# Start-up reordering, grouped aggregate adds, and moving the between-layer row copy from the Vector to the Scalar engine

A Trainium2 kernel in raw Bass, reviewed for correctness before it was run.

## The reference

~~~python
import numpy as np
import jax
import jax.numpy as jnp
def _softmax(x, axis=-1):
    return jax.nn.softmax(x, axis=axis)
def _gelu(x):
    return jax.nn.gelu(x, approximate=True)
def _silu(x):
    return jax.nn.silu(x)
def _sigmoid(x):
    return jax.nn.sigmoid(x)
def _layernorm(x, axis=-1, eps=1e-05):
    m = jnp.mean(x, axis=axis, keepdims=True)
    v = jnp.var(x, axis=axis, keepdims=True)
    return (x - m) / jnp.sqrt(v + eps)
def _scatter_add(tgt, idx, src, axis=0):
    return tgt.at[idx].add(src)
def _segment_sum(src, seg, n):
    return jax.ops.segment_sum(src, seg, n)
kernel_name = 'mk_gnn_preln_d1_gnn_r8_5a7bb6'
def setup_inputs(seed: int=0):
    np.random.seed(seed)
    _w = jnp.asarray
    def _rec_inputs():
        import jax
        import jax.numpy as jnp
        _gk = jax.random.key(seed)
        x = 0.0001712 + 1 * jax.random.normal(jax.random.fold_in(_gk, 1), (12500, 16), jnp.float32)
        src = jax.random.randint(jax.random.fold_in(_gk, 2), (400000,), 0, 12500, jnp.int32)
        dst = jax.random.randint(jax.random.fold_in(_gk, 3), (400000,), 0, 12500, jnp.int32)
        _o = jnp.argsort(dst, stable=True)
        src = src[_o]
        dst = dst[_o]
        edge_attr_8 = 0.000714719 + 1.00021 * jax.random.normal(jax.random.fold_in(_gk, 11), (400000, 8), jnp.float32)
        return (x, src, dst, edge_attr_8)
    x, src, dst, edge_attr_8 = _rec_inputs()
    def _L0_gnn_setup():
        import jax, jax.numpy as jnp
        import numpy as np
        N_NODES = 6250
        N_EDGES = 50000
        D = 16
        E_FEAT = 8
        N_LAYERS = 3
        BN_EPS = 1e-05
        def _nnconv(x, src, dst, edge_attr, ew, eb, rw, rb):
            W = (edge_attr @ ew + eb).reshape(edge_attr.shape[0], x.shape[1], rw.shape[1])
            xj = x[src]
            msg = jnp.einsum('ei,eio->eo', xj, W)
            agg = jax.ops.segment_sum(msg, dst, num_segments=x.shape[0])
            return agg + x @ rw + rb
        def _batchnorm(x, gamma, beta):
            mean = jnp.mean(x, axis=0)
            var = jnp.mean(jnp.square(x - mean), axis=0)
            return (x - mean) * jax.lax.rsqrt(var + BN_EPS) * gamma + beta
        key = jax.random.key(seed)
        ks = jax.random.split(key, 12)
        x = jax.random.normal(ks[0], (N_NODES, D), dtype=jnp.float32)
        edge_index = jax.random.randint(ks[1], (2, N_EDGES), 0, N_NODES, dtype=jnp.int64)
        edge_attr = jax.random.normal(ks[2], (N_EDGES, E_FEAT), dtype=jnp.float32)
        s = 0.1
        edge_w = jax.random.normal(ks[3], (N_LAYERS, E_FEAT, D * D), dtype=jnp.float32) * s
        edge_b = jax.random.normal(ks[4], (N_LAYERS, D * D), dtype=jnp.float32) * s
        root_w = jax.random.normal(ks[5], (N_LAYERS, D, D), dtype=jnp.float32) * s
        root_b = jax.random.normal(ks[6], (N_LAYERS, D), dtype=jnp.float32) * s
        bn_gamma = jnp.ones((N_LAYERS - 1, D), dtype=jnp.float32)
        bn_beta = jnp.zeros((N_LAYERS - 1, D), dtype=jnp.float32)
        pred_w = jax.random.normal(ks[7], (D, D), dtype=jnp.float32) * s
        pred_b = jax.random.normal(ks[8], (D,), dtype=jnp.float32) * s
        return {'x': x, 'edge_index': edge_index, 'edge_attr': edge_attr, 'edge_w': edge_w, 'edge_b': edge_b, 'root_w': root_w, 'root_b': root_b, 'bn_gamma': bn_gamma, 'bn_beta': bn_beta, 'pred_w': pred_w, 'pred_b': pred_b}
    _L0_gnn_all = _L0_gnn_setup()
    _L0_gnn_in = {k: v for k, v in _L0_gnn_all.items() if k in ('edge_w', 'edge_b', 'root_w', 'root_b', 'bn_gamma', 'bn_beta', 'pred_w', 'pred_b')}
    del _L0_gnn_all
    return {'x': x, 'src': src, 'dst': dst, 'edge_attr_8': edge_attr_8, 'L0_gnn_edge_w': _L0_gnn_in['edge_w'], 'L0_gnn_edge_b': _L0_gnn_in['edge_b'], 'L0_gnn_root_w': _L0_gnn_in['root_w'], 'L0_gnn_root_b': _L0_gnn_in['root_b'], 'L0_gnn_bn_gamma': _L0_gnn_in['bn_gamma'], 'L0_gnn_bn_beta': _L0_gnn_in['bn_beta'], 'L0_gnn_pred_w': _L0_gnn_in['pred_w'], 'L0_gnn_pred_b': _L0_gnn_in['pred_b']}
def reference(x, src, dst, edge_attr_8, L0_gnn_edge_w, L0_gnn_edge_b, L0_gnn_root_w, L0_gnn_root_b, L0_gnn_bn_gamma, L0_gnn_bn_beta, L0_gnn_pred_w, L0_gnn_pred_b):
    import jax
    import jax.numpy as jnp
    def _L0_gnn_ref(x, edge_index, edge_attr, edge_w, edge_b, root_w, root_b, bn_gamma, bn_beta, pred_w, pred_b):
        import jax, jax.numpy as jnp
        import numpy as np
        N_NODES = 6250
        N_EDGES = 50000
        D = 16
        E_FEAT = 8
        N_LAYERS = 3
        BN_EPS = 1e-05
        def _nnconv(x, src, dst, edge_attr, ew, eb, rw, rb):
            W = (edge_attr @ ew + eb).reshape(edge_attr.shape[0], x.shape[1], rw.shape[1])
            xj = x[src]
            msg = jnp.einsum('ei,eio->eo', xj, W)
            agg = jax.ops.segment_sum(msg, dst, num_segments=x.shape[0])
            return agg + x @ rw + rb
        def _batchnorm(x, gamma, beta):
            mean = jnp.mean(x, axis=0)
            var = jnp.mean(jnp.square(x - mean), axis=0)
            return (x - mean) * jax.lax.rsqrt(var + BN_EPS) * gamma + beta
        src, dst = (edge_index[0], edge_index[1])
        h = x
        for i in range(N_LAYERS - 1):
            h = _nnconv(h, src, dst, edge_attr, edge_w[i], edge_b[i], root_w[i], root_b[i])
            h = _batchnorm(h, bn_gamma[i], bn_beta[i])
            h = jax.nn.relu(h)
        h = _nnconv(h, src, dst, edge_attr, edge_w[-1], edge_b[-1], root_w[-1], root_b[-1])
        h = jax.nn.relu(h)
        return h @ pred_w + pred_b
    edge_index = jnp.stack([src, dst])
    h = jnp.maximum(_layernorm(x, axis=-1), 0.0)
    x = x + _L0_gnn_ref(h, edge_index, edge_attr_8, L0_gnn_edge_w, L0_gnn_edge_b, L0_gnn_root_w, L0_gnn_root_b, L0_gnn_bn_gamma, L0_gnn_bn_beta, L0_gnn_pred_w, L0_gnn_pred_b)
    return x
_drawn_inputs = setup_inputs
def setup_inputs(seed=0):
    import zlib
    import numpy as np
    out = dict(_drawn_inputs(seed))
    spreads = {'L0_gnn_bn_gamma': (1.0, 0.2), 'L0_gnn_bn_beta': (0.0, 0.1)}
    factors = {'L0_gnn_root_b': 7.314}
    for name, (base, spread) in spreads.items():
        noise = np.random.default_rng([zlib.crc32(name.encode()), seed]).standard_normal(out[name].shape)
        drawn = base * np.exp(spread * noise) if base else spread * noise
        out[name] = jnp.asarray(drawn.astype(out[name].dtype))
    for name, factor in factors.items():
        out[name] = (out[name] * factor).astype(out[name].dtype)
    return out
~~~

## The kernel before

This version passed the check below.

Parts that the change does not touch are left out, as marked.

~~~python
from contextlib import ExitStack
import concourse.bass as bass
from concourse import mybir
P = 128
ALU = mybir.AluOpType
ACT = mybir.ActivationFunctionType
AX_X = mybir.AxisListType.X
F32 = mybir.dt.float32
F32R = mybir.dt.float32r
I16 = mybir.dt.int16
I32 = mybir.dt.int32
U8 = mybir.dt.uint8
TILES = 25
PICKED = 9
FETCHED = TILES - PICKED
FOLD = 4
FOLD_BITS = 2
BANKS = 4
SLOTS = 5
PAIR = 2
CUT = 14
ROUNDS = 4
QUAD = 4
PARTS = (slice(0, 5), slice(5, 9))
HALF = 5
KEYS = 3
TURNS = 3
WIN = 112
NODE_P = 125
ROOM = 4
SUB = 4
EPS = 1e-5
CREDIT = SLOTS
def gnn_kernel(nc, x, src, dst, edge_attr, edge_w, edge_b, root_w, root_b, gamma, beta, pred_w, pred_b, out):
    N, D = x.shape
    E, F = edge_attr.shape
    L = edge_w.shape[0]
    FD = F * D
    GE = P * TILES
    G = E // GE
    BODIES = G // SLOTS
    PER = N // NODE_P
    CHUNKS = PER // SUB
    CN = NODE_P * SUB
    WINDOWS = -(-N // WIN)
    assert E == G * GE and G == BODIES * SLOTS and FD == P and D * (F + 1) <= 512
    assert N == NODE_P * PER and PER == CHUNKS * SUB and CHUNKS % SLOTS == 0 and CN <= 512
    FINE = -(-N // (P * FOLD))
    SELW = FINE * D
    assert SELW <= 512
    table = nc.dram_tensor("node_table", [N, D], F32, kind="Internal").ap()
    keys = nc.dram_tensor("edge_keys", [G * PICKED, P], I16, kind="Internal").ap()
# ... lines 53 to 60 left out
    with ExitStack() as ctx:
        def sb(name, shape, dt=F32):
            return ctx.enter_context(nc.sbuf_tensor(name, shape, dt))
        def ps(name, shape):
            return ctx.enter_context(nc.psum_tensor(name, shape, F32))
        def sem(name):
            return ctx.enter_context(nc.semaphore(name))
        idx = [sb(f"idx{u}", [P, FETCHED], I32) for u in range(SLOTS)]
        ea = [sb(f"ea{u}", [P, TILES, F]) for u in range(SLOTS)]
        WIDTH = D + FD
        CUTS, WHOLES = CUT * WIDTH, (TILES - CUT) * WIDTH
        ROUND = CUTS // ROUNDS
# ... lines 73 to 94 left out
        NODES = FOLD * SELW
# ... lines 96 to 100 left out
        GP = G * PICKED
        USED = max(PER * D, NODES)
# ... lines 103 to 164 left out
        QUADS = -(-G // QUAD)
# ... lines 166 to 169 left out
        Z_T = 2 * (D + FD)
# ... lines 171 to 175 left out
        WIDE = TILES * F
# ... lines 177 to 258 left out
        def bodies(eng):
            for b in range(BODIES):
                yield b, b == 0, b == BODIES - 1
        def node_chunks(eng, n0):
            for c in range(CHUNKS):
                yield c, c % SLOTS, n0 + c
        def quad_of(layer, g):
            return layer * QUADS + g // QUAD
        def ends_quad(g):
# ... lines 268 to 270 left out
        FAR = WINDOWS - 1
# ... lines 272 to 275 left out
        def _(sp):
# ... lines 277 to 285 left out
            def write_table(layer):
                sp.wait_ge(s_rows, layer + 1)
                sp.dma_start(table.rearrange("(p m) d -> p m d", m=PER), rows[:]).then_inc(s_table, 16)
                sp.wait_ge(s_table, layer * 16 + 16)
                sp.wait_ge(s_tail, layer + 1)
# ... lines 291 to 297 left out
            def load_far(layer):
                with sp.Fori(0, G) as g:
                    n = layer * G + g
                    sp.wait_ge(s_fgo, n + 1)
                    for cols, of_src, of_ea in ((cols_f, src_f, ea_f), (cols_p, src_p, ea_p)):
                        sp.dma_start(far_idx[:, cols], of_src[bass.ds(g, 1), :, :]
                                     .rearrange("g p j -> (g p) j")).then_inc(s_fload, 16)
                        sp.dma_start(far_ea[:, cols, :], of_ea[bass.ds(g, 1), :, :, :]
                                     .rearrange("g p j f -> (g p) j f")).then_inc(s_fload, 16)
            def load_edges(layer, b, u):
                sp.wait_ge(s_prod, layer * G + b * SLOTS + (u + 1))
                g = bass.ds(b * SLOTS + u, 1)
                sp.dma_start(idx[u][:], src_f[g, :, :].rearrange("g p j -> (g p) j")).then_inc(s_idx[u], 16)
                sp.dma_start(ea[u][:, cols_f, :], ea_f[g, :, :, :]
                             .rearrange("g p j f -> (g p) j f")).then_inc(s_idx[u], 16)
                sp.dma_start(ea[u][:, cols_p, :], ea_p[g, :, :, :]
                             .rearrange("g p j f -> (g p) j f")).then_inc(s_idx[u], 16)
            def load_keys(layer, b, u):
                sp.wait_ge(s_keyd, 16)
                sp.wait_ge(s_low, (layer * G + b * SLOTS) * 2 + (2 * u + 2 * CREDIT - 2))
                sp.dma_start(
                    key[u % KEYS][:].rearrange("p t e -> p (t e)"),
                    keys[bass.ds((b * SLOTS + u) * PICKED, PICKED), :].rearrange("(a t) e -> a (t e)", a=1)
                    .to_broadcast([P, PICKED * P])).then_inc(s_key[u], 16)
            AHEAD = 2
            def load_others(layer):
                for u in range(AHEAD, SLOTS):
                    load_keys(layer, 0, u)
                for b in range(1, BODIES):
                    for u in range(SLOTS):
                        load_edges(layer, b, u)
                        load_keys(layer, b, u)
                far = farthest(sp)
                with sp.If(far > WIN - 1):
                    load_far(layer)
                sp.sem_inc(s_mark, 1)
            for u in range(SLOTS):
                load_edges(0, 0, u)
            write_table(0)
            for u in range(AHEAD):
                load_keys(0, 0, u)
            for layer in range(L - 1):
                load_others(layer)
                for u in range(SLOTS):
                    load_edges(layer + 1, 0, u)
                for u in range(AHEAD):
                    load_keys(layer + 1, 0, u)
                write_table(layer + 1)
            load_others(L - 1)
            sp.wait_ge(s_bn, L)
            sp.dma_start(x_nm, x.rearrange("(p m) d -> p m d", m=PER)).then_inc(s_x, 16)
            sp.wait_ge(s_rows, L + 1)
            sp.dma_start(out.rearrange("(p m) d -> p m d", m=PER), rows[:]).then_inc(s_out, 16)
            sp.wait_ge(s_out, 16)
        @block.gpsimd
        def _(pool):
            pool.iota(col_i[:], [[1, P]], base=0, channel_multiplier=0).then_inc(s_iota, 1)
            pool.iota(row_i[:], [[0, 1]], base=0, channel_multiplier=1).then_inc(s_iota, 1)
            for k in range(FOLD):
                pool.iota(low_id_i[:, k:k + 1], [[0, 1]], base=k * P, channel_multiplier=1).then_inc(s_iota, 1)
            def gather_far(layer):
                with pool.Fori(0, G) as g:
                    pool.wait_ge(s_fload, (layer * G + g) * 64 + 64)
                    apart(pool)
                    for j in range(TILES):
                        pool.indirect_dma_start(
                            out=x_far[:, j, 0:D], out_offset=None, in_=table[:, :],
                            in_offset=bass.IndirectOffsetOnAxis(ap=far_idx[:, j:j + 1], axis=0),
                        ).then_inc(s_fgath, 16)
            def gather(layer):
# ... lines 368 to 386 left out
        def _(dve):
# ... lines 388 to 410 left out
            nc.vector.tensor_copy(p_col, col[:, 0:WIN]).then_inc(s_col, 1)
            nc.vector.tensor_scalar(ident[:], col[:], row[:, 0:1], None, ALU.is_equal).then_inc(s_ident, 1)
            dve.wait_ge(s_x, 16)
            step(nc.vector.tensor_reduce(ln_m[:], x_nm, AX_X, ALU.add))
# ... lines 415 to 419 left out
            step(nc.vector.tensor_tensor(squares, rows[:], rows[:], ALU.mult))
            nc.vector.tensor_reduce(ln_v[:], squares, AX_X, ALU.add).then_inc(s_var, 1)
            dve.wait_ge(s_std, 1)
            step(nc.vector.reciprocal(ln_r[:], ln_v[:]))
            ln_rb = ln_r[:].unsqueeze(2).to_broadcast([NODE_P, PER, D])
            step(nc.vector.tensor_tensor(rows[:], rows[:], ln_rb, ALU.mult))
            clear_tail()
            nc.vector.tensor_scalar(rows[:], rows[:], 0.0, None, ALU.max).then_inc(s_rows, 1)
            dve.wait_ge(s_src, 16)
            step(nc.vector.tensor_scalar(src_int, src_pick, 7 + FOLD_BITS, None, ALU.logical_shift_right))
            step(nc.vector.tensor_copy(fine[:].rearrange("p (g j) -> p g j", g=G), src_int))
            step(nc.vector.tensor_scalar(src_int, src_pick, P * FOLD - 1, None, ALU.bitwise_and))
            nc.vector.tensor_copy(key_f, src_int).then_inc(s_keyf, 1)
            for c in range(PICKED):
                dve.wait_ge(s_keyT, c + 1)
                nc.vector.tensor_copy(key16[:, c, :], bank[c % 2][0:G, 0:P]).then_inc(s_key16, 1)
            dve.wait_ge(s_dst, 32)
            step(nc.vector.tensor_copy(dst_at, dst_at.bitcast(I32)))
            step(nc.vector.tensor_reduce(low_p[:], dst_at, AX_X, ALU.min))
            step(nc.vector.memset(ones[:], 1.0))
            dve.sem_inc(s_base, 1)
            dve.wait_ge(s_baseT, 1)
            step(nc.vector.tensor_reduce(low_c[:], bank[0][0:G, 0:P], AX_X, ALU.min))
            nc.vector.tensor_scalar(low_d[:], ident[0:G, 0:G], low_c[:], None, ALU.mult).then_inc(s_base, 1)
            dve.wait_ge(s_baseT, 2)
            nc.vector.tensor_copy(base_i[:], bank[1][:, 0:G])
            step(nc.vector.tensor_copy(low_a[:], bank[1][:, 0:G]))
            low_b = low_a[:].unsqueeze(2).to_broadcast([P, G, TILES])
            step(nc.vector.tensor_tensor(dst_rel[:], dst_at, low_b, ALU.subtract))
            nc.vector.tensor_reduce(far_p[:], dst_rel[:].rearrange("p g j -> p (g j)"), AX_X,
                                    ALU.max).then_inc(s_base, 1)
            dve.wait_ge(s_baseT, 3)
            step(nc.vector.tensor_reduce(far_a[0:1, :], bank[0][0:1, 0:P], AX_X, ALU.max))
            nc.vector.tensor_copy(far_i[0:1, :], far_a[0:1, :]).then_inc(s_flag, 1)
# ... lines 454 to 458 left out
            def root_sums(layer):
                for c, u, n in node_chunks(dve, layer * 2 * CHUNKS):
                    dve.wait_ge(s_root, n + (1 + CREDIT))
                    nc.vector.tensor_scalar(chunk_of(c), p_r[u % TURNS], rb_all[:, bass.ds(layer, 1)], None,
                                            ALU.add).then_inc(s_node, 1)
                dve.wait_ge(s_node, (layer * 2 + 1) * CHUNKS + CREDIT)
                apart(dve)
            def segments_far(layer):
                with dve.Fori(0, G) as g:
# ... lines 468 to 470 left out
                    nc.vector.tensor_copy(far_rel[:], dst_rel[:, bass.ds(g, 1), :].rearrange("p g j -> p (g j)"))
                    nc.vector.tensor_copy(far_col[:], low_a[:, bass.ds(g, 1)]).then_inc(s_fv, 1)
                    dve.wait_ge(s_fload, n * 64 + 64)
                    dve.wait_ge(s_fgath, n * (16 * TILES) + 16 * TILES)
                    products(x_far, x_far[:, :, 0:D], far_ea[:]).then_inc(s_fprod, 1)
                    with dve.Fori(0, FAR) as w:
                        m = n * FAR + w
                        dve.wait_ge(s_fv, done + w * 3 + 1)
                        nc.vector.tensor_scalar(far_rel[:], far_rel[:], -float(WIN), None, ALU.add).then_inc(s_fv, 1)
                        nc.vector.tensor_scalar(far_col[:], far_col[:], float(WIN), float(N), ALU.add,
                                                ALU.min).then_inc(s_fv, 1)
# ... lines 482 to 488 left out
                        dve.wait_ge(s_fmm, m + 1)
                        nc.vector.tensor_tensor(here, here, p_agg[:, 0, :], ALU.add).then_inc(s_fadd, 1)
                        dve.wait_ge(s_fadd, m + 1)
                        apart(dve)
# ... lines 493 to 502 left out
            def split_nodes(layer):
                dve.wait_ge(s_keyd, 16)
                dve.wait_ge(s_nload, (layer + 1) * (16 * (FOLD + 1)))
                nc.vector.tensor_scalar(nodes_cut.bitcast(I32), nodes_raw.bitcast(I32), -(1 << 12), None,
# ... lines 507 to 512 left out
            def compare_targets(layer, b, u):
                k = layer * G + b * SLOTS + u
                dve.wait_ge(s_seg, k + CREDIT - 1)
                rel = dst_rel[:, bass.ds(b * SLOTS + u, 1), :].rearrange("p g j -> p (g j)")
                onehots(hot[k % PAIR], rel).then_inc(s_hot, 1)
            def set_masks(layer, b, u):
                k = layer * G + b * SLOTS + u
                g = b * SLOTS + u
                dve.wait_ge(s_taken, k * PICKED)
                nc.vector.tensor_tensor(
                    mask[k % PAIR][:], p_col[:, 0:FINE].unsqueeze(1).to_broadcast([P, PICKED, FINE]),
                    fine[:, g * PICKED:(g + 1) * PICKED].unsqueeze(2).to_broadcast([P, PICKED, FINE]),
                    ALU.is_equal).then_inc(s_mask, 1)
            def take_picks(layer, b, u, half, lower_of=None):
# ... lines 527 to 530 left out
                for t in range(t0, t1):
                    dve.wait_ge(s_pick, k * PICKED + t + (1 + PICKED))
                    nc.vector.tensor_tensor(
                        spread[:, t - t0, :, :],
                        mask[k % PAIR][:, t, :].unsqueeze(1).to_broadcast([P, D, FINE]),
                        p_sel[t % BANKS].rearrange("p (d f) -> p d f", d=D), ALU.mult).then_inc(s_taken, 1)
                    if lower_of is not None and t < ROUNDS:
                        take_lower(lower_of, t)
                dve.wait_ge(s_taken, k * PICKED + (t1 + PICKED))
                nc.vector.tensor_reduce(xg[u % SLOTS][:, FETCHED + t0:FETCHED + t1, :],
                                        spread[:, 0:t1 - t0, :, :], AX_X, ALU.add).then_inc(s_xg, 1)
            def multiply_split(layer, b, u):
                k = layer * G + b * SLOTS + u
# ... lines 544 to 549 left out
            def multiply_whole(layer, b, u):
                k = layer * G + b * SLOTS + u
                dve.wait_ge(s_xg, k * 2 + 2)
                dve.wait_ge(s_seg, k + CREDIT - 1)
                products(xw[k % PAIR], xg[u][:, CUT:TILES, :], p_ea[k % PAIR][:, CUT:TILES, :]).then_inc(s_prod, 1)
            def cut_upper(k):
                dve.wait_ge(s_xc, 2 * k + 1)
                dve.wait_ge(s_first_prod, k + 1)
                if k:
                    dve.wait_ge(s_upper, k)
                nc.vector.tensor_scalar(xcut.bitcast(I32), xbig[:, 0:CUTS].bitcast(I32), -(1 << 12), None,
                                        ALU.bitwise_and).then_inc(s_cut, 1)
            def take_lower(k, r):
                here = slice(r * ROUND, (r + 1) * ROUND)
                lower = xparts[:, 1, :, :].rearrange("p a b -> p (a b)")
                dve.wait_ge(s_round, ROUNDS * k + r + 1)
                dve.wait_ge(s_seg, k + CREDIT)
                nc.vector.tensor_tensor(lower[:, here], xbig[:, here], p_cut, ALU.subtract).then_inc(s_lower, 1)
            def join(k):
                dve.wait_ge(s_zl, k + 1)
                nc.vector.tensor_tensor(z[:], z_lower[:], p_z, ALU.add).then_inc(s_z, 1)
            def add(layer, b, u):
                k = layer * G + b * SLOTS + u
                base = dve.value_load(base_i[0:1, bass.ds(b * SLOTS + u, 1)], min_val=0, max_val=N - 1)
                here = agg[:, bass.ds(base, WIN)]
                dve.wait_ge(s_mm, quad_of(layer, b * SLOTS + u) + 1)
                dve.wait_ge(s_add, k + CREDIT)
                nc.vector.tensor_tensor(here, here, p_agg[:, (b * SLOTS + u) % QUAD, :], ALU.add).then_inc(s_add, 1)
            def add_quad(layer, g):
                for i in range(g - g % QUAD, g + 1):
                    add(layer, i // SLOTS, i % SLOTS)
            def copy_features(layer, b, u):
                body = layer * BODIES + b + u // SLOTS
                k = layer * G + b * SLOTS + u
                u = u % SLOTS
                dve.wait_ge(s_idx[u], body * 48 + 48)
                dve.wait_ge(s_prod, k + CREDIT - 1)
                nc.vector.tensor_copy(p_ea[k % PAIR], ea[u][:]).then_inc(s_ea, 1)
            def segments(layer):
                copy_features(layer, 0, 0)
                set_masks(layer, 0, 0)
                set_masks(layer, 0, 1)
                take_picks(layer, 0, 0, 0)
                take_picks(layer, 0, 0, 1)
                for b, first, last in bodies(dve):
                    for u in range(SLOTS):
                        another = not (last and u == SLOTS - 1)
                        k = layer * G + b * SLOTS + u
                        multiply_split(layer, b, u)
# ... lines 599 to 615 left out
                add_quad(layer, G - 1)
                dve.wait_ge(s_add, layer * G + (G + CREDIT))
                apart(dve)
                far = farthest(dve)
# ... lines 620 to 623 left out
            dve.wait_ge(s_const, 8 * 16)
            set_weights(0)
            compare_targets(0, 0, 0)
            split_nodes(0)
            root_sums(0)
            BN_STEPS = 6
            for layer in range(L - 1):
                segments(layer)
                taken = [0]
                def link(ins):
                    taken[0] += 1
                    ins.then_inc(s_v, 1)
                    dve.wait_ge(s_v, layer * BN_STEPS + (steps[0] + taken[0]))
                dve.sem_inc(s_sum, 1)
                clear_tail()
                for c, u, n in node_chunks(dve, (layer * 2 + 1) * CHUNKS):
                    nc.vector.bn_stats(bn_s[:, bass.ds(c, 1), :].rearrange("d c s -> d (c s)"),
                                       agg[:, bass.ds(c * CN, CN)]).then_inc(s_stats, 1)
                    dve.wait_ge(s_root, n + (1 + CREDIT))
                    nc.vector.tensor_copy(rows[:, bass.ds(c * SUB, SUB), :], p_t[u % TURNS]).then_inc(s_node, 1)
                dve.wait_ge(s_stats, layer * CHUNKS + CHUNKS)
                apart(dve)
                nc.vector.bn_aggr(bn_m[:], bn_s[:].rearrange("d c s -> d (c s)")).then_inc(s_var, 1)
                dve.wait_ge(s_std, layer + 2)
                link(nc.vector.reciprocal(bn_r[:], bn_d[:]))
                link(nc.vector.tensor_tensor(bn_a[:], bn_r[:], gam[:, bass.ds(layer, 1)], ALU.mult))
                link(nc.vector.tensor_tensor(bn_t[:], bn_m[:, 0:1], bn_a[:], ALU.mult))
                link(nc.vector.tensor_tensor(bn_b[:], bet[:, bass.ds(layer, 1)], bn_t[:], ALU.subtract))
                dve.sem_inc(s_bn, 1)
                nc.vector.tensor_scalar(bn_diag[:, 0:D], ident[0:D, 0:D], bn_a[:], None, ALU.mult)
                nc.vector.tensor_scalar(bn_diag[:, D:2 * D], ident[0:D, 0:D], bn_b[:], None,
                                        ALU.mult).then_inc(s_diag, 1)
                set_weights(layer + 1)
                dve.wait_ge(s_norm, layer + 1)
                dve.wait_ge(s_node, (layer * 2 + 2) * CHUNKS + CREDIT)
                apart(dve)
                scale, shift = (p_norm[:, i * D:(i + 1) * D].unsqueeze(1).to_broadcast([NODE_P, PER, D])
                                for i in range(2))
                link(nc.vector.tensor_tensor(rows[:], rows[:], scale, ALU.mult))
                link(nc.vector.tensor_tensor(rows[:], rows[:], shift, ALU.add))
                assert taken[0] == BN_STEPS
                nc.vector.tensor_scalar(rows[:], rows[:], 0.0, None, ALU.max).then_inc(s_rows, 1)
                compare_targets(layer + 1, 0, 0)
                root_sums(layer + 1)
                split_nodes(layer + 1)
            segments(L - 1)
            dve.sem_inc(s_bn, 1)
            dve.wait_ge(s_x, 32)
            for c, u, n in node_chunks(dve, (2 * L - 1) * CHUNKS):
                dve.wait_ge(s_root, n + (1 + CREDIT))
                nc.vector.tensor_tensor(rows[:, bass.ds(c * SUB, SUB), :], p_t[u % TURNS],
                                        x_nm[:, bass.ds(c * SUB, SUB), :], ALU.add).then_inc(s_node, 1)
            dve.wait_ge(s_node, 2 * L * CHUNKS + CREDIT)
            nc.vector.tensor_tensor(rows[:], rows[:], pb[:].unsqueeze(1).to_broadcast([NODE_P, PER, D]),
                                    ALU.add).then_inc(s_rows, 1)
        @block.scalar
        def _(act):
            act.dma_start(src_pick, src_p.rearrange("g p j -> p g j")).then_inc(s_src, 16)
            dst_i = dst_at.bitcast(I32)
            act.dma_start(dst_i[:, :, cols_f], dst_f.rearrange("g p j -> p g j")).then_inc(s_dst, 16)
            act.dma_start(dst_i[:, :, cols_p], dst_p.rearrange("g p j -> p g j")).then_inc(s_dst, 16)
            act.wait_ge(s_var, 1)
            nc.scalar.activation(ln_v[:], ln_v[:], ACT.Sqrt, bias=eps[0:NODE_P, :], scale=1.0 / D).then_inc(s_std, 1)
            act.wait_ge(s_rows, 1)
            for cb in range(CHUNKS // SLOTS):
                for u in range(SLOTS):
                    c = cb * SLOTS + u
                    nc.scalar.activation(stage[u], rows[:, bass.ds(c * SUB, SUB), :], ACT.Copy).then_inc(s_stage, 1)
                for u in range(SLOTS):
                    c = cb * SLOTS + u
                    act.wait_ge(s_chT, cb * SLOTS + (u + 1))
                    nc.scalar.activation(chunk_of(c), p_r[u % TURNS], ACT.Copy).then_inc(s_first, 1)
            act.wait_ge(s_key16, PICKED)
            act.dma_start(keys.rearrange("(c q) p -> q c p", q=G), key16).then_inc(s_keyd, 16)
            act.wait_ge(s_first, CHUNKS)
            def normed(number, function=ACT.Relu, **norm):
                for c, u, n in node_chunks(act, number * CHUNKS):
                    act.wait_ge(s_root, n + 1)
                    nc.scalar.activation(hT[u][:], chunk_of(c), function, **norm).then_inc(s_hT, 1)
            normed(0)
            def copy_lower(k):
                act.wait_ge(s_seg, k + (1 + CREDIT))
                nc.scalar.activation(z_lower[:], p_parts[:, D + FD:], ACT.Copy).then_inc(s_zl, 1)
            def copy_upper(k):
                act.wait_ge(s_cut, k + 1)
                nc.scalar.activation(xparts[:, 0, :, :].rearrange("p a b -> p (a b)"), xcut, ACT.Copy)
                for r in range(ROUNDS):
                    if k + r:
                        act.wait_ge(s_lower, ROUNDS * k + r)
                    last = nc.scalar.activation(p_cut, xcut[:, r * ROUND:(r + 1) * ROUND], ACT.Copy)
                    last.then_inc(s_round, 1)
                act.wait_ge(s_round, ROUNDS * k + ROUNDS)
                act.sem_inc(s_upper, 1)
            def copy_transposed(s_trans, count, s_copied, place=0):
                act.wait_ge(s_trans, count)
                nc.scalar.activation(zT[:, place, :], p_zT, ACT.Copy)
                nc.scalar.activation(zxT[:, place, :], p_zxT, ACT.Copy).then_inc(s_copied, 1)
            def copy_sums(layer, g):
                if g % QUAD == 0 and layer + g:
                    act.wait_ge(s_mm, quad_of(layer, g))
                copy_transposed(s_T, layer * G + g + 1, s_zT, g % QUAD)
            def copy_segments_far(layer):
                with act.Fori(0, G) as g:
                    with act.Fori(0, FAR) as w:
                        m = (layer * G + g) * FAR + w
                        act.wait_ge(s_fseg, m + 1)
                        nc.scalar.activation(z[:], p_z, ACT.Copy).then_inc(s_fz, 1)
                        copy_transposed(s_fT, m + 1, s_fzT)
            def compare_keys(layer, b, u, half):
# ... lines 733 to 736 left out
                act.wait_ge(s_key[u], body * 16 + 16)
                act.wait_ge(s_pick, k * PICKED + tiles.stop)
                before = k * (4 * FOLD) + half * 2 * FOLD
                act.wait_ge(s_dist, before + 1)
# ... lines 741 to 749 left out
            def copy_rows(layer, b, u):
                k = layer * G + b * SLOTS + u
                act.wait_ge(s_gath[u], (layer * BODIES + b) * (16 * FETCHED) + 16 * FETCHED)
                if k:
                    act.wait_ge(s_lower, ROUNDS * k)
                nc.scalar.activation(xs[:, :, 0:D], xg[u][:, 0:CUT, :], ACT.Copy).then_inc(s_xc, 1)
            def copy_other_rows(layer, b, u):
                k = layer * G + b * SLOTS + u
                act.wait_ge(s_xg, k * 2 + 2)
                act.wait_ge(s_seg, k + CREDIT - 1)
                nc.scalar.activation(xw[k % PAIR][:, :, 0:D], xg[u][:, CUT:TILES, :], ACT.Copy).then_inc(s_xc, 1)
            def copy_segments(layer):
                for u, half in ((0, 0), (0, 1), (1, 0), (1, 1)):
# ... lines 763 to 766 left out
                        copy_rows(layer, b, u)
                        if not (first and u == 0):
                            copy_lower(k - 1)
                        copy_other_rows(layer, b, u)
                        copy_upper(k)
                        if not (first and u == 0):
                            copy_sums(layer, b * SLOTS + u - 1)
                        if not (last and u >= SLOTS - 2):
                            compare_keys(layer, b, u + 2, 0)
                            compare_keys(layer, b, u + 2, 1)
                copy_lower(layer * G + (G - 1))
                copy_sums(layer, G - 1)
                far = farthest(act)
                with act.If(far > WIN - 1):
                    copy_segments_far(layer)
                act.sem_inc(s_mark, 1)
            for layer in range(L - 1):
                copy_segments(layer)
                act.wait_ge(s_sum, layer + 1)
                normed(layer * 2 + 1, ACT.Copy)
                act.wait_ge(s_var, layer + 2)
                nc.scalar.activation(bn_d[:], bn_m[:, 1:2], ACT.Sqrt, bias=eps[0:D, :]).then_inc(s_std, 1)
                act.wait_ge(s_bn, layer + 1)
                normed(layer * 2 + 2, bias=bn_b[:], scale=bn_a[:])
            copy_segments(L - 1)
            act.wait_ge(s_bn, L)
            normed(2 * L - 1)
        @block.tensor
        def _(pe):
            for _ in range(PICKED):
                pe.sem_inc(s_pick, 1)
            for _ in range(CREDIT):
                pe.sem_inc(s_root, 1)
                pe.sem_inc(s_seg, 1)
            pe.wait_ge(s_ident, 1)
            for cb in range(CHUNKS // SLOTS):
                for u in range(SLOTS):
                    pe.wait_ge(s_stage, cb * SLOTS + (u + 1))
                    if u >= TURNS:
                        pe.wait_ge(s_first, cb * SLOTS + (u - TURNS + 1))
                    for m in range(SUB):
                        last = nc.tensor.transpose(p_r[u % TURNS][:, m, :], stage[u][:, m, :],
                                                   ident[0:NODE_P, 0:NODE_P])
                    last.then_inc(s_chT, 1)
            pe.wait_ge(s_keyf, 1)
            flat = key_f.rearrange("p g j -> p (g j)")
            for c in range(PICKED):
                if c >= 2:
                    pe.wait_ge(s_key16, c - 1)
                nc.tensor.transpose(bank[c % 2][0:G, 0:P], flat[:, c * G:(c + 1) * G], ident[:]).then_inc(s_keyT, 1)
            pe.wait_ge(s_key16, PICKED)
            pe.wait_ge(s_base, 1)
            nc.tensor.transpose(bank[0][0:G, 0:P], low_p[:], ident[:]).then_inc(s_baseT, 1)
            pe.wait_ge(s_base, 2)
            nc.tensor.matmul(bank[1][:, 0:G], ones[0:G, :], low_d[:], start=True, stop=True).then_inc(s_baseT, 1)
            pe.wait_ge(s_base, 3)
            nc.tensor.transpose(bank[0][0:1, 0:P], far_p[:], ident[:]).then_inc(s_baseT, 1)
            pe.wait_ge(s_first, CHUNKS)
            def root_products(layer):
                pe.wait_ge(s_w, layer + 1)
                apart(pe)
                for c, u, n in node_chunks(pe, layer * 2 * CHUNKS):
                    pe.wait_ge(s_hT, n + 1)
                    pe.wait_ge(s_node, n + (CREDIT - 1))
                    apart(pe)
                    nc.tensor.matmul(p_r[u % TURNS], rw_now[:], hT[u][:], start=True, stop=True).then_inc(s_root, 1)
            root_products(0)
            def sum_tiles(wholes, onehots):
                for j in (*range(CUT - 1), *range(CUT, TILES), CUT - 1):
                    ends = dict(start=j == 0, stop=j == CUT - 1)
                    if j < CUT:
                        last = nc.tensor.matmul(p_parts, onehots[:, j, :],
                                                xparts[:, :, j, :], **ends)
                    else:
                        nc.tensor.matmul(p_z, onehots[:, j, :].bitcast(F32), wholes[:, j - CUT, :], **ends)
                return last
            def sum_tiles_far(products, onehots):
                for j in range(TILES):
                    last = nc.tensor.matmul(p_z, onehots[:, j, :].bitcast(F32), products[:, j, :],
                                            start=j == 0, stop=j == TILES - 1)
                return last
            def transpose_sums():
                nc.tensor.transpose(p_zT, z[:, D:D + FD], ident[0:WIN, 0:WIN])
                return nc.tensor.transpose(p_zxT, z[:, 0:D], ident[0:WIN, 0:WIN])
            def messages(count=1):
                to = p_agg[:, 0:count, :].rearrange("d q w -> d (q w)")
                nc.tensor.matmul(to, w_now[:], zT[:, 0:count, :].rearrange("p q w -> p (q w)"), start=True, stop=False)
                return nc.tensor.matmul(to, eb_now[:], zxT[:, 0:count, :].rearrange("d q w -> d (q w)"),
                                        start=False, stop=True)
            def segment_sums_far(layer):
                with pe.Fori(0, G) as g:
# ... lines 858 to 867 left out
            def pick(layer, b, u, t):
                k = layer * G + b * SLOTS + u
                for half, tiles in enumerate(PARTS):
                    if t == tiles.start:
                        pe.wait_ge(s_low, k * 2 + (half + 1 + 2 * CREDIT))
                before = t - BANKS if t >= BANKS else max(range(t, PICKED, BANKS)) - PICKED
                pe.wait_ge(s_taken, k * PICKED + (before + 1 + PICKED))
                for f in range(FOLD):
                    for i in (1, 0):
# ... lines 877 to 884 left out
            def messages_of(layer, g):
                count = g % QUAD + 1
                pe.wait_ge(s_zT, layer * G + g + 1)
                pe.wait_ge(s_add, layer * G + g - count + 1 + CREDIT)
                messages(count).then_inc(s_mm, 1)
            def segment_sums(layer):
                pe.wait_ge(s_nodes, layer + 1)
                apart(pe)
                pe.wait_ge(s_node, (layer * 2 + 1) * CHUNKS + CREDIT)
                apart(pe)
                for t in range(PICKED):
                    pick(layer, 0, 0, t)
                for b, first, last in bodies(pe):
                    for u in range(SLOTS):
# ... lines 899 to 907 left out
                        pe.wait_ge(s_xc, 2 * k + 2)
                        pe.wait_ge(s_prod, k + (1 + CREDIT))
                        pe.wait_ge(s_upper, k + 1)
                        pe.wait_ge(s_lower, ROUNDS * k + ROUNDS)
# ... lines 912 to 917 left out
                with pe.If(far > WIN - 1):
                    segment_sums_far(layer)
                pe.sem_inc(s_mark, 1)
            for layer in range(L - 1):
                segment_sums(layer)
                for c, u, n in node_chunks(pe, (layer * 2 + 1) * CHUNKS):
                    pe.wait_ge(s_hT, n + 1)
                    pe.wait_ge(s_node, n + (CREDIT - 1))
                    apart(pe)
                    for m in range(SUB):
                        last = nc.tensor.transpose(p_t[u % TURNS][:, m, :], hT[u][:, m, :], ident[0:D, 0:D])
                    last.then_inc(s_root, 1)
                pe.wait_ge(s_diag, layer + 1)
                apart(pe)
                nc.tensor.matmul(p_norm, ones[0:D, 0:NODE_P], bn_diag[:], start=True, stop=True).then_inc(s_norm, 1)
                root_products(layer + 1)
            segment_sums(L - 1)
            for c, u, n in node_chunks(pe, (2 * L - 1) * CHUNKS):
                pe.wait_ge(s_hT, n + 1)
                pe.wait_ge(s_node, n + (CREDIT - 1))
                apart(pe)
                for m in range(SUB):
                    last = nc.tensor.matmul(p_t[u % TURNS][:, m, :], hT[u][:, m, :], pw[:], start=True, stop=True)
                last.then_inc(s_root, 1)
def kernel(**inputs):
    import numpy as _np
    import concourse.bacc as _bacc
    from concourse import mybir as _mybir
    from concourse.bass_utils import run_bass_kernel_spmd as _run
    w = {k.removeprefix("L0_gnn_"): _np.asarray(v) for k, v in inputs.items()}
    laid = {
        "x": w["x"], "src": w["src"], "dst": w["dst"], "edge_attr": w["edge_attr_8"],
        "edge_w": w["edge_w"], "edge_b": w["edge_b"], "root_w": w["root_w"],
        "root_b": w["root_b"].T, "gamma": w["bn_gamma"].T, "beta": w["bn_beta"].T,
        "pred_w": w["pred_w"], "pred_b": w["pred_b"],
    }
    nc = _bacc.Bacc("TRN2", target_bir_lowering=False, num_devices=1)
    arrays, args = {}, []
    for name, a in laid.items():
        a = _np.ascontiguousarray(a)
        arrays[f"in_{name}"] = a
        args.append(nc.dram_tensor(f"in_{name}", a.shape, _mybir.dt.from_np(a.dtype), kind="ExternalInput").ap())
    o = nc.dram_tensor("out_x", w["x"].shape, _mybir.dt.float32, kind="ExternalOutput").ap()
# ... lines 961 to 964 left out
~~~

## The change

The change shortens the start-up and the gap between layers. The target loads are split between two issuing queues, the key transposes run ahead of the node-chunk transposes and the key store ahead of all but the first five of them, and the window bases are found in the middle of those transposes. The four adds of a quad now load their bases together, ahead of one `s_mm` wait. Between layers the Scalar engine copies transposed chunks from PSUM straight into `rows` while the Vector engine computes batch statistics, and the `hT` waits are renumbered because one staging pass per layer is gone.

~~~diff
--- before.py
+++ after.py
@@ -332,8 +332,9 @@
                     load_far(layer)
                 sp.sem_inc(s_mark, 1)
             for u in range(SLOTS):
                 load_edges(0, 0, u)
+            sp.dma_start(dst_at.bitcast(I32)[:, :, cols_p], dst_p.rearrange("g p j -> p g j")).then_inc(s_dst, 16)
             write_table(0)
             for u in range(AHEAD):
                 load_keys(0, 0, u)
             for layer in range(L - 1):
@@ -567,18 +568,16 @@
                 nc.vector.tensor_tensor(lower[:, here], xbig[:, here], p_cut, ALU.subtract).then_inc(s_lower, 1)
             def join(k):
                 dve.wait_ge(s_zl, k + 1)
                 nc.vector.tensor_tensor(z[:], z_lower[:], p_z, ALU.add).then_inc(s_z, 1)
-            def add(layer, b, u):
-                k = layer * G + b * SLOTS + u
-                base = dve.value_load(base_i[0:1, bass.ds(b * SLOTS + u, 1)], min_val=0, max_val=N - 1)
-                here = agg[:, bass.ds(base, WIN)]
-                dve.wait_ge(s_mm, quad_of(layer, b * SLOTS + u) + 1)
-                dve.wait_ge(s_add, k + CREDIT)
-                nc.vector.tensor_tensor(here, here, p_agg[:, (b * SLOTS + u) % QUAD, :], ALU.add).then_inc(s_add, 1)
             def add_quad(layer, g):
-                for i in range(g - g % QUAD, g + 1):
-                    add(layer, i // SLOTS, i % SLOTS)
+                group = range(g - g % QUAD, g + 1)
+                bases = [dve.value_load(base_i[0:1, i:i + 1], min_val=0, max_val=N - 1) for i in group]
+                dve.wait_ge(s_mm, quad_of(layer, g) + 1)
+                for i, base in zip(group, bases):
+                    here = agg[:, bass.ds(base, WIN)]
+                    dve.wait_ge(s_add, layer * G + i + CREDIT)
+                    nc.vector.tensor_tensor(here, here, p_agg[:, i % QUAD, :], ALU.add).then_inc(s_add, 1)
             def copy_features(layer, b, u):
                 body = layer * BODIES + b + u // SLOTS
                 k = layer * G + b * SLOTS + u
                 u = u % SLOTS
@@ -638,10 +637,8 @@
                 clear_tail()
                 for c, u, n in node_chunks(dve, (layer * 2 + 1) * CHUNKS):
                     nc.vector.bn_stats(bn_s[:, bass.ds(c, 1), :].rearrange("d c s -> d (c s)"),
                                        agg[:, bass.ds(c * CN, CN)]).then_inc(s_stats, 1)
-                    dve.wait_ge(s_root, n + (1 + CREDIT))
-                    nc.vector.tensor_copy(rows[:, bass.ds(c * SUB, SUB), :], p_t[u % TURNS]).then_inc(s_node, 1)
                 dve.wait_ge(s_stats, layer * CHUNKS + CHUNKS)
                 apart(dve)
                 nc.vector.bn_aggr(bn_m[:], bn_s[:].rearrange("d c s -> d (c s)")).then_inc(s_var, 1)
                 dve.wait_ge(s_std, layer + 2)
@@ -678,24 +675,23 @@
                                     ALU.add).then_inc(s_rows, 1)
         @block.scalar
         def _(act):
             act.dma_start(src_pick, src_p.rearrange("g p j -> p g j")).then_inc(s_src, 16)
-            dst_i = dst_at.bitcast(I32)
-            act.dma_start(dst_i[:, :, cols_f], dst_f.rearrange("g p j -> p g j")).then_inc(s_dst, 16)
-            act.dma_start(dst_i[:, :, cols_p], dst_p.rearrange("g p j -> p g j")).then_inc(s_dst, 16)
             act.wait_ge(s_var, 1)
             nc.scalar.activation(ln_v[:], ln_v[:], ACT.Sqrt, bias=eps[0:NODE_P, :], scale=1.0 / D).then_inc(s_std, 1)
+            act.dma_start(dst_at.bitcast(I32)[:, :, cols_f], dst_f.rearrange("g p j -> p g j")).then_inc(s_dst, 16)
             act.wait_ge(s_rows, 1)
             for cb in range(CHUNKS // SLOTS):
+                if cb == 1:
+                    act.wait_ge(s_key16, PICKED)
+                    act.dma_start(keys.rearrange("(c q) p -> q c p", q=G), key16).then_inc(s_keyd, 16)
                 for u in range(SLOTS):
                     c = cb * SLOTS + u
                     nc.scalar.activation(stage[u], rows[:, bass.ds(c * SUB, SUB), :], ACT.Copy).then_inc(s_stage, 1)
                 for u in range(SLOTS):
                     c = cb * SLOTS + u
                     act.wait_ge(s_chT, cb * SLOTS + (u + 1))
                     nc.scalar.activation(chunk_of(c), p_r[u % TURNS], ACT.Copy).then_inc(s_first, 1)
-            act.wait_ge(s_key16, PICKED)
-            act.dma_start(keys.rearrange("(c q) p -> q c p", q=G), key16).then_inc(s_keyd, 16)
             act.wait_ge(s_first, CHUNKS)
             def normed(number, function=ACT.Relu, **norm):
                 for c, u, n in node_chunks(act, number * CHUNKS):
                     act.wait_ge(s_root, n + 1)
@@ -781,10 +777,11 @@
                     copy_segments_far(layer)
                 act.sem_inc(s_mark, 1)
             for layer in range(L - 1):
                 copy_segments(layer)
-                act.wait_ge(s_sum, layer + 1)
-                normed(layer * 2 + 1, ACT.Copy)
+                for c, u, n in node_chunks(act, (layer * 2 + 1) * CHUNKS):
+                    act.wait_ge(s_root, n + (1 + CREDIT))
+                    nc.scalar.activation(rows[:, bass.ds(c * SUB, SUB), :], p_t[u % TURNS], ACT.Copy).then_inc(s_node, 1)
                 act.wait_ge(s_var, layer + 2)
                 nc.scalar.activation(bn_d[:], bn_m[:, 1:2], ACT.Sqrt, bias=eps[0:D, :]).then_inc(s_std, 1)
                 act.wait_ge(s_bn, layer + 1)
                 normed(layer * 2 + 2, bias=bn_b[:], scale=bn_a[:])
@@ -798,36 +795,39 @@
             for _ in range(CREDIT):
                 pe.sem_inc(s_root, 1)
                 pe.sem_inc(s_seg, 1)
             pe.wait_ge(s_ident, 1)
+            pe.wait_ge(s_keyf, 1)
+            flat = key_f.rearrange("p g j -> p (g j)")
+            for c in range(PICKED):
+                if c >= 2:
+                    pe.wait_ge(s_key16, c - 1)
+                nc.tensor.transpose(bank[c % 2][0:G, 0:P], flat[:, c * G:(c + 1) * G], ident[:]).then_inc(s_keyT, 1)
+            def find_bases():
+                pe.wait_ge(s_key16, PICKED)
+                pe.wait_ge(s_base, 1)
+                nc.tensor.transpose(bank[0][0:G, 0:P], low_p[:], ident[:]).then_inc(s_baseT, 1)
+                pe.wait_ge(s_base, 2)
+                nc.tensor.matmul(bank[1][:, 0:G], ones[0:G, :], low_d[:], start=True, stop=True).then_inc(s_baseT, 1)
+                pe.wait_ge(s_base, 3)
+                nc.tensor.transpose(bank[0][0:1, 0:P], far_p[:], ident[:]).then_inc(s_baseT, 1)
             for cb in range(CHUNKS // SLOTS):
+                if cb == CHUNKS // SLOTS - 2:
+                    find_bases()
                 for u in range(SLOTS):
                     pe.wait_ge(s_stage, cb * SLOTS + (u + 1))
                     if u >= TURNS:
                         pe.wait_ge(s_first, cb * SLOTS + (u - TURNS + 1))
                     for m in range(SUB):
                         last = nc.tensor.transpose(p_r[u % TURNS][:, m, :], stage[u][:, m, :],
                                                    ident[0:NODE_P, 0:NODE_P])
                     last.then_inc(s_chT, 1)
-            pe.wait_ge(s_keyf, 1)
-            flat = key_f.rearrange("p g j -> p (g j)")
-            for c in range(PICKED):
-                if c >= 2:
-                    pe.wait_ge(s_key16, c - 1)
-                nc.tensor.transpose(bank[c % 2][0:G, 0:P], flat[:, c * G:(c + 1) * G], ident[:]).then_inc(s_keyT, 1)
-            pe.wait_ge(s_key16, PICKED)
-            pe.wait_ge(s_base, 1)
-            nc.tensor.transpose(bank[0][0:G, 0:P], low_p[:], ident[:]).then_inc(s_baseT, 1)
-            pe.wait_ge(s_base, 2)
-            nc.tensor.matmul(bank[1][:, 0:G], ones[0:G, :], low_d[:], start=True, stop=True).then_inc(s_baseT, 1)
-            pe.wait_ge(s_base, 3)
-            nc.tensor.transpose(bank[0][0:1, 0:P], far_p[:], ident[:]).then_inc(s_baseT, 1)
             pe.wait_ge(s_first, CHUNKS)
             def root_products(layer):
                 pe.wait_ge(s_w, layer + 1)
                 apart(pe)
                 for c, u, n in node_chunks(pe, layer * 2 * CHUNKS):
-                    pe.wait_ge(s_hT, n + 1)
+                    pe.wait_ge(s_hT, layer * CHUNKS + c + 1)
                     pe.wait_ge(s_node, n + (CREDIT - 1))
                     apart(pe)
                     nc.tensor.matmul(p_r[u % TURNS], rw_now[:], hT[u][:], start=True, stop=True).then_inc(s_root, 1)
             root_products(0)
@@ -932,9 +932,9 @@
                 nc.tensor.matmul(p_norm, ones[0:D, 0:NODE_P], bn_diag[:], start=True, stop=True).then_inc(s_norm, 1)
                 root_products(layer + 1)
             segment_sums(L - 1)
             for c, u, n in node_chunks(pe, (2 * L - 1) * CHUNKS):
-                pe.wait_ge(s_hT, n + 1)
+                pe.wait_ge(s_hT, L * CHUNKS + c + 1)
                 pe.wait_ge(s_node, n + (CREDIT - 1))
                 apart(pe)
                 for m in range(SUB):
                     last = nc.tensor.matmul(p_t[u % TURNS][:, m, :], hT[u][:, m, :], pw[:], start=True, stop=True)
~~~

## The check

The check is the build for the chip, then a run in the instruction-level simulator with its race detector on. The run must end, and the outputs must be finite and agree with the reference within bounds. The ways it can end:

A. it passes
B. a data race: two accesses to the same memory (SBUF, PSUM or DRAM) that nothing orders, a PSUM bank conflict among them
C. a semaphore race: a wait that different increments can meet, or an increment or clear that is not ordered with a wait and can change what the wait sees
D. deadlock or hang: instructions wait on each other for ever, whether the build finds the cycle, the simulator stops, or the run times out
E. NaN or inf turns up in an output or on the way
F. wrong values: finite, but they differ from the reference by more than the check allows
G. a read of memory that was never written or still holds another tile's data, or an access out of bounds
H. the build refuses the kernel: no space, an operand or instruction that the hardware rules do not allow, or a check of the builder such as low-precision accumulation
I. the chip stops the program with an error

## The review, before the run

Sizes: PER = 100, CHUNKS = 25, SLOTS = CREDIT = 5, TURNS = 3, L = 3.

**Between layers: `s_hT`, `s_root`, `hT` (highest risk).**
- Before, ScalarE ran `normed(layer * 2 + 1, ACT.Copy)`. It waited on `s_sum`, copied `chunk_of(c)` into `hT[u]` and incremented `s_hT` 25 times. PE transposed `hT[u]` into `p_t`, and VectorE copied `p_t` to `rows`.
- Now that `normed` call is gone. ScalarE does `act.wait_ge(s_root, n + (1 + CREDIT))` and copies `p_t` itself.
- No hunk touches the PE loop between layers. It still has `pe.wait_ge(s_hT, n + 1)` and `nc.tensor.transpose(p_t[u % TURNS][:, m, :], hT[u][:, m, :], ...)`, with n starting at `(layer * 2 + 1) * CHUNKS`.

Values at the end of layer 0's segments:
- `s_hT` is 25, all from `normed(0)`. `root_products(0)` waits for at most 25, so it passes.
- `s_root` is 5 credits + 25 products = 30.
- PE, c = 0, n = 25: waits for `s_hT` >= 26.
- ScalarE, c = 0, n = 25: waits for `s_root` >= 31.
- The 31st `s_root` comes only from that PE transpose. The 26th `s_hT` comes only from `normed(layer * 2 + 2, ...)`, which ScalarE reaches after this copy loop. Each engine waits for the other.

The rest then stops:
- VectorE finishes `bn_stats` and `bn_aggr`, then waits for `s_std` >= 2, which ScalarE gives after its loop.
- SP stops in `write_table(1)` on `s_rows` >= 2, and the next layer's gathers need that table.

The other renumbered waits show the intended count. `layer * CHUNKS + c + 1` in `root_products` and `L * CHUNKS + c + 1` at the end match four `normed` passes, with none for the middle transposes. The middle loop belongs to the old count. Its source should have become `chunk_of(c)`, ordered by `s_sum`, which VectorE still increments and ScalarE no longer waits on. Lowering the wait alone would transpose stale `hT`.

**`s_node`.** PE needs 29 at n = 25. The credits plus `root_sums(0)` give 30, so this is not the blocker.

**Start-up order.**
- Key transposes need `s_keyf`, which VectorE gives without needing chunk transposes. ScalarE's wait for `s_key16` at `cb == 1` is therefore met. No cycle.
- `find_bases` at cb = 3 needs `s_base` 1 to 3. VectorE needs `s_dst` = 32, supplied by SP before `write_table(0)` and by ScalarE before its `s_rows` wait. No cycle.
- `bank[0]` and `bank[1]`: the old code wrote keys there while ScalarE could still be reading all three `p_r` turns, so they are separate from `p_r`. Reuse inside `find_bases` is held by `s_key16` and `s_base`.
- `key16` against `stage`: the old order kept key copies after every stage read, and the new order does not. Their allocations are not shown; an alias would be a race. This is the main residual doubt before layer 0.

**`s_dst`.** Two queues add 16 each, and the only visible wait is for the full 32. `dst_at` was previously loaded with no wait at all, so later issue does not add an overlap with earlier users.

**`add_quad`.** One `s_mm` wait covers the quad. Adds remain chained by `s_add` at `layer * G + i + CREDIT`, so overlapping windows stay ordered. At most four bases are live. Safe.

**Shapes and dtypes.** The ScalarE copy from fp32 `p_t` to `rows` has the shapes of the old VectorE copy. Numerics are unchanged.

**Least trust:** the unchanged PE transpose loop between layers, against the new ScalarE loop that waits for it.

A 2%, B 4%, C 2%, D 89%, E 0.5%, F 1%, G 0.5%, H 1%, I 0%

Forecast: D

## The result

The version deadlocked.

~~~text
DeadlockException: Deadlock detected!
simulate(): machine quiescent with 21 timeline(s) still parked — deadlock:
  core 0 I-1018: parked on SemWait { wait: SyncWait { sync_type: semaphore, id: 110, ant_name: Some("rows_ready"), wait_mode: sem_ge_imm, wait_value: Some(2), wait_reg: None }, receive_overhead_ns: 0 }
  core 0 I-31767: parked on SemWait { wait: SyncWait { sync_type: semaphore, id: 109, ant_name: Some("std_ready"), wait_mode: sem_ge_imm, wait_value: Some(2), wait_reg: None }, receive_overhead_ns: 7 }
  core 0 I-31769: parked on DeviceAcquire { device: Engine { engine: DVE, component: WAIT_STAGE }, role: OTHER, parts: DeviceParts { mask: 65535, mode: 0 } }
  core 0 I-31771: parked on DeviceAcquire { device: Engine { engine: DVE, component: WAIT_STAGE }, role: OTHER, parts: DeviceParts { mask: 65535, mode: 0 } }
  core 0 I-31773: parked on DeviceAcquire { device: Engine { engine: DVE, component: WAIT_STAGE }, role: OTHER, parts: DeviceParts { mask: 65535, mode: 0 } }
  core 0 I-31775: parked on DeviceAcquire { device: Engine { engine: DVE, component: WAIT_STAGE }, role: OTHER, parts: DeviceParts { mask: 65535, mode: 0 } }
  core 0 I-57858: parked on SemWait { wait: SyncWait { sync_type: semaphore, id: 119, ant_name: Some("chunk_products"), wait_mode: sem_ge_imm, wait_value: Some(31), wait_reg: None }, receive_overhead_ns: 8 }
  core 0 I-57860: parked on DeviceAcquire { device: Engine { engine: Activation, component: WAIT_STAGE }, role: OTHER, parts: DeviceParts { mask: 65535, mode: 0 } }
  core 0 I-57862: parked on DeviceAcquire { device: Engine { engine: Activation, component: WAIT_STAGE }, role: OTHER, parts: DeviceParts { mask: 65535, mode: 0 } }
  core 0 I-57864: parked on DeviceAcquire { device: Engine { engine: Activation, component: WAIT_STAGE }, role: OTHER, parts: DeviceParts { mask: 65535, mode: 0 } }
  core 0 I-57866: parked on DeviceAcquire { device: Engine { engine: Activation, component: WAIT_STAGE }, role: OTHER, parts: DeviceParts { mask: 65535, mode: 0 } }
  core 0 I-57868: parked on DeviceAcquire { device: Engine { engine: Activation, component: WAIT_STAGE }, role: OTHER, parts: DeviceParts { mask: 65535, mode: 0 } }
  core 0 I-57870: parked on DeviceAcquire { device: Engine { engine: Activation, component: WAIT_STAGE }, role: OTHER, parts: DeviceParts { mask: 65535, mode: 0 } }
  core 0 I-57872: parked on DeviceAcquire { device: Engine { engine: Activation, component: WAIT_STAGE }, role: OTHER, parts: DeviceParts { mask: 65535, mode: 0 } }
[cut]
~~~

## The repair

A later version passed the same check. Against the failing version:

~~~diff
--- before.py
+++ after.py
@@ -914,24 +914,24 @@
                         sum_tiles(xw[k % PAIR], hot[k % PAIR]).then_inc(s_seg, 1)
                 transposes_of(layer * G + (G - 1))
                 messages_of(layer, G - 1)
                 far = farthest(pe)
                 with pe.If(far > WIN - 1):
                     segment_sums_far(layer)
                 pe.sem_inc(s_mark, 1)
             for layer in range(L - 1):
                 segment_sums(layer)
+                pe.wait_ge(s_sum, layer + 1)
                 for c, u, n in node_chunks(pe, (layer * 2 + 1) * CHUNKS):
-                    pe.wait_ge(s_hT, n + 1)
                     pe.wait_ge(s_node, n + (CREDIT - 1))
                     apart(pe)
                     for m in range(SUB):
-                        last = nc.tensor.transpose(p_t[u % TURNS][:, m, :], hT[u][:, m, :], ident[0:D, 0:D])
+                        last = nc.tensor.transpose(p_t[u % TURNS][:, m, :], chunk_of(c)[:, m, :], ident[0:D, 0:D])
                     last.then_inc(s_root, 1)
                 pe.wait_ge(s_diag, layer + 1)
                 apart(pe)
                 nc.tensor.matmul(p_norm, ones[0:D, 0:NODE_P], bn_diag[:], start=True, stop=True).then_inc(s_norm, 1)
                 root_products(layer + 1)
             segment_sums(L - 1)
             for c, u, n in node_chunks(pe, (2 * L - 1) * CHUNKS):
                 pe.wait_ge(s_hT, L * CHUNKS + c + 1)
                 pe.wait_ge(s_node, n + (CREDIT - 1))
~~~

## Which parts matter

Each of these was run through the same check:

- only the part of the repair at lines 923 to 924 (from `for c, u, n in node_chunks(pe, (layer * 2 + 1) * CHUNKS):`) of the failing version: gave wrong values ("output 0 (12500, 16): relative error 3.901e+00 (under 2e-2 is asked for); farthest at (10465, 7): -45.62188720703125 for -5.200847625732422")
- only the part of the repair at lines 928 to 928 (from `last = nc.tensor.transpose(p_t[u % TURNS][:, m, :], hT[u][:, m, :], id`) of the failing version: deadlocked, as before

## Why

**The fault.** The change gives the row copy between layers to ScalarE and removes `normed(layer * 2 + 1, ACT.Copy)`. That pass was the middle producer of `s_hT`, and it filled the `hT` buffers that the PE transposes read. The PE loop between layers was left as it was: it still has `pe.wait_ge(s_hT, n + 1)` and still transposes `hT[u][:, m, :]`.

**Code order on the two engines, layer 0.**
- ScalarE runs `normed(0)`, then `copy_segments(0)`, then the new copy loop, then the `Sqrt` that increments `s_std`, then `normed(layer * 2 + 2, ...)`.
- PE runs `root_products(0)`, then `segment_sums(0)`, then the transpose loop, whose body waits on `s_hT` before it transposes and increments `s_root`.

**The counts.** CHUNKS is 25 and CREDIT is 5. `normed(0)` leaves `s_hT` at 25. Five credits and 25 root products leave `s_root` at 30. In both middle loops n starts at 25.
- On its first trip PE needs `s_hT` >= 26. The 26th increment is the first of `normed(2)`, which ScalarE reaches only after its copy loop.
- On its first trip ScalarE needs `s_root` >= 25 + 1 + 5 = 31. The 31st increment belongs to the PE transposes behind the `s_hT` wait.

Each engine therefore waits for something that comes after the other's present wait.

**The message.**
- `chunk_products` at 31 fits ScalarE's wait on `s_root`. The Activation instructions parked on `WAIT_STAGE` queue behind it.
- `std_ready` at 2 fits VectorE's `dve.wait_ge(s_std, layer + 2)`; the increment comes from the `Sqrt` after ScalarE's loop.
- `rows_ready` at 2 fits SP in `write_table(1)`, which needs rows that VectorE has not finished.
- The printed part of the message shows no PE wait; that half rests on the code.

**The repair.** It has two parts, and the part runs show that neither is enough.
- The first part inserts `pe.wait_ge(s_sum, layer + 1)` and deletes the `s_hT` wait. Alone, it ends the deadlock and gives wrong values, with a relative error of 3.901e+00. PE then transposes `hT`, which no pass has filled with the aggregate.
- The second part changes the transpose source to `chunk_of(c)[:, m, :]`. Alone, it still deadlocks, because the `s_hT` wait remains.

Together they cure the fault: PE reads the summed chunk directly. `s_sum` comes after VectorE has waited for its adds, so the read is ordered after them. The first part by itself only removes the hang.

By the code, dropping the `s_hT` wait without adding the `s_sum` wait would leave PE free to read chunks while VectorE still makes the layer's last add (G is 125, so the last group holds one). That split was not run.

**What has nothing to do with it.** The repair leaves alone the moved `dst` loads, the earlier key transposes and key store, `find_bases` and the grouped `add_quad`, and the version with them passes. The renumbered waits in `root_products` and at the end also stay. They match four `normed` passes, a total of 100.

**Not settled.** The message is cut, so the remaining parked timelines are unseen, and the definitions that tie the printed semaphore names to `s_root`, `s_std` and `s_rows` are left out.

## On a chip

Yes, it would hang on a chip too: the counts in the code make the PE and ScalarE waits unsatisfiable whatever the timing. The Trainium skill's page "Debugging Trainium Hangs" lists an unsatisfiable set of semaphore waits among the usual causes of a kernel hang, which ends as an execution timeout.

## The review in hindsight

The review forecast D and named the cause. The deciding step was to ask which code could still supply the 26th `s_hT` after a `normed` call had been deleted, and to place that supplier in ScalarE's order: "The 26th `s_hT` comes only from `normed(layer * 2 + 2, ...)`, which ScalarE reaches after this copy loop."

The tool's values bear out its numbers: 31 on `chunk_products`, 2 on `std_ready`, and 2 on `rows_ready` for SP in `write_table(1)`.

It also looked at a loop that no hunk touches, and it used the renumbered waits as evidence of the intended count. It named both things that the repair puts in, the `s_sum` ordering and the `chunk_of(c)` source. Its statement "Lowering the wait alone would transpose stale `hT`" agrees with the part run that replaced the wait by the `s_sum` wait, kept `hT` as the source and gave wrong values.

The doubt about `key16` and `stage` sharing memory rested on allocations that are left out. The repaired version keeps that order and passes.

## What to carry to other kernels

When a change removes a pass that increments a semaphore or fills a buffer, list every remaining wait on that semaphore and every reader of that buffer, including loops the change does not touch. For each wait, find the increment that meets it and check that its engine reaches it without first needing the waiter. Removing the stale wait is not enough if the data source is stale too: here replacing that wait by the `s_sum` wait, with the source kept, turned the hang into wrong values, and changing only the source left the hang.
